# A change to a kernel

A Trainium2 kernel in raw Bass. Each change is traced through the code before it is run; then its result is given, and at the end why.

## The inputs

The reference program's inputs, by name, type and shape:

~~~text
L0_attn_x: float32 [2, 1024, 128]
L0_attn_W_Q: float32 [128, 128]
L0_attn_W_KV: float32 [128, 256]
L0_attn_W1: float32 [128, 128]
L0_attn_b1: float32 [128]
L0_attn_W2: float32 [128, 128]
L0_attn_b2: float32 [128]
L0_ffn_n1_w: float32 [128]
L0_ffn_n2_w: float32 [128]
L0_ffn_wq: float32 [128, 128]
L0_ffn_wk: float32 [128, 128]
L0_ffn_wv: float32 [128, 128]
L0_ffn_wo: float32 [128, 128]
L0_ffn_qn_w: float32 [8]
L0_ffn_kn_w: float32 [8]
L0_ffn_gate_w: float32 [4, 128]
L0_ffn_e0_up: float32 [256, 128]
L0_ffn_e0_down: float32 [128, 256]
L0_ffn_e1_w1: float32 [256, 128]
L0_ffn_e1_w2: float32 [256, 128]
L0_ffn_e1_down: float32 [128, 256]
L0_ffn_e2_l1: float32 [256, 128]
L0_ffn_e2_l2: float32 [256, 256]
L0_ffn_e2_l3: float32 [256, 256]
L0_ffn_e2_l4: float32 [128, 256]
L0_ffn_e3_down: float32 [128, 128]
L0_ffn_e3_up: float32 [256, 128]
L0_ffn_e3_out: float32 [128, 256]
L1_attn_W_K: float32 [16, 64, 128]
L1_attn_W_Q: float32 [16, 64, 128]
L1_attn_W_V: float32 [16, 64, 128]
L1_attn_W_O: float32 [128, 1024]
L1_ffn_Wg: float32 [128, 8]
L1_ffn_W11: float32 [8, 128, 256]
L1_ffn_W12: float32 [8, 128, 256]
L1_ffn_W2: float32 [8, 256, 128]
~~~

## The kernel

This version passes the check below. Parts that the changes do not touch are left out, as marked.

~~~python
from contextlib import ExitStack
import numpy as np
import concourse.bass as bass
from concourse import mybir
F32 = mybir.dt.float32
F32R = mybir.dt.float32r
BF16 = mybir.dt.bfloat16
I32 = mybir.dt.int32
ALU = mybir.AluOpType
ACT = mybir.ActivationFunctionType
AX = mybir.AxisListType
P = 128
B, S, D = 2, 1024, 128
NT = B * S // P
TB = S // P
NC = B * S // 512
# ... lines 17 to 20 left out
CS = 64
# ... lines 22 to 25 left out
HG = 4
QM = 24
M_ZERO = 32
H1, HD1 = 16, 64
# ... lines 30 to 38 left out
def offsets(parts):
    at, out = 0, {}
# ... lines 41 to 45 left out
W1_AT, W1_N = offsets(W1_PARTS)
class Steps:
    def __init__(self, sem, names):
        self.sem, self.names = sem, list(names)
        self.per_trip = len(self.names)
        self.index = {n: i + 1 for i, n in enumerate(self.names)}
    def at(self, name, trip, back=0):
        return trip * self.per_trip + (self.index[name] + self.per_trip * (1 - back))
def program(nc, x_in, w0_in, w1_in, out):
    with ExitStack() as ctx:
        def sb(name, shape, dt=F32):
            return ctx.enter_context(nc.sbuf_tensor(name, shape, dt))
        def sem(name):
            return ctx.enter_context(nc.semaphore(name))
        PS = ctx.enter_context(nc.psum_tensor("PS", [P, 8, 512], F32))
        X = sb("X", [P, NT, D])
        XN = sb("XN", [P, NT, D])
        XT = sb("XT", [P, B * S])
        W0 = sb("W0", [P, W0_N])
        W1 = sb("W1", [P, W1_N])
        ident = sb("ident", [P, P])
        ident_b = sb("ident_b", [P, P], BF16)
        mask_qk = sb("mask_qk", [P, P], BF16)
        mask_kq = sb("mask_kq", [P, P], BF16)
# ... lines 70 to 94 left out
        STN = 3 * P + 2 * P + 2
        st = sb("st", [P, STN])
# ... lines 97 to 108 left out
        taken = [0]
        def area(n):
            taken[0] += n
            assert taken[0] <= 15360, taken
            return arena[:, taken[0] - n:taken[0]]
        QKV = area(NT * 3 * D).rearrange("p (t n) -> p t n", t=NT)
        LO = area(NT * 2 * D).rearrange("p (t n) -> p t n", t=NT)
        tmq = area(TB * P).rearrange("p (t n) -> p t n", t=TB)
        tmk = area(TB * P).rearrange("p (t n) -> p t n", t=TB)
        tmv = area(TB * P).rearrange("p (t n) -> p t n", t=TB)
        Z0 = area(NT * D).rearrange("p (t n) -> p t n", t=NT)
        taken[0] = 0
        Z0T = area(B * S)
        taken[0] = 0
# ... lines 123 to 137 stand in the diff
        qtb = sb("qtb", [P, S], F32R)
# ... lines 139 to 144 stand in the diff
        hss, hsd = ots[:, 0, :], ots[:, 1, :]
        wqkv_n = sb("wqkv_n", [P, 3 * D])
        lg = sb("lg", [P, NT, 8])
        lgm = sb("lgm", [P, NT, 8], I32)
        lgx = sb("lgx", [P, NT])
# ... lines 150 to 156 left out
        def w0(name, lo=0, hi=None):
            a, b = W0_AT[name]
            return W0[:, a + lo:(b if hi is None else a + hi)]
        def w1(name, lo=0, hi=None):
# ... lines 161 to 203 left out
        SWEEP_B = [(c, j) for c in range(2) for j in range(4 * c + 4)]
        NB = len(SWEEP_B)
        LAST = [3, NB - 1]
# ... lines 207 to 215 left out
        a0_pe = Steps(sem("a0_products"), pe_names)
        a0_act = Steps(sem("a0_scalar"), ["qa", "qb"] + [("ex", n, h) for n in range(NB) for h in range(HG)])
        a0_dve = Steps(sem("a0_vector"), ["ka"] + [("mx", h, i) for h in range(HG) for i in range(TB)]
# ... lines 219 to 223 left out
        HU = {}
# ... lines 225 to 243 left out
        seq0 = []
        for u, spec in enumerate(units):
# ... lines 246 to 248 left out
            if spec[0] == ("e3b", 1):
                seq0.append(("dn", 1))
        seq0 += [("dn", 3), ("dn", 2)]
        DOWN = {0: ("e0_down", "e0h"), 1: ("e1_down", "e1v"), 2: ("e2_l4", "e2c"), 3: ("e3_out", "e3b")}
        dn_order = [s[1] for s in seq0 if s[0] == "dn"]
        m0_pe = Steps(sem("m0_products"), seq0)
        m0_act = Steps(sem("m0_scalar"), [("u", u) for u, s in enumerate(units) if s[3] in ("gelu", "silu")])
        dve0 = []
        for kind, u in seq0:
            if kind == "u" and units[u][3] == "silu":
                dve0.append(("sg", u))
            elif kind == "u" and units[u][3] == "times":
                dve0.append(("tm", u))
            elif kind == "dn":
                dve0 += [("ac", u, i) for i in range(4)]
        m0_dve = Steps(sem("m0_vector"), dve0)
# ... lines 265 to 290 stand in the diff
            if m < NM1:
                m1pe += [("u", 2 * m), ("u", 2 * m + 1)]
                m1dve += [("mu", 2 * m), ("mu", 2 * m + 1)]
            if m >= 1:
                m1pe += [("dn", m - 1)]
                m1dve += [("ac", m - 1, i) for i in range(4)]
        m1_pe = Steps(sem("m1_products"), m1pe)
        m1_act = Steps(sem("m1_silu"), [("u", u) for u in range(2 * NM1)])
        m1_dve = Steps(sem("m1_vector"), m1dve)
        m1_pool = Steps(sem("m1_staged"), ["w0", "w1"])
# ... lines 301 to 310 left out
            sem("ttt_out_tanh"), sem("ttt_out_silu"), sem("ttt_out_added"))
        z0_ps, z0_cp, ao_ps, ao_add, xf_tile, xf_ps, xf_cp = (
            sem("z0_turned"), sem("z0_copied"), sem("ao_products"), sem("ao_added"), sem("xf_tile"),
            sem("xf_turned"), sem("xf_copied"))
# ... lines 315 to 320 stand in the diff
            return ap[:, bass.ds(t, n), :]
        block = ctx.enter_context(nc.Block())
        @block.sync
        def _(sp):
            xs = x_in.rearrange("(t p) d -> p t d", p=P)
            sp.dma_start(X[:, 0:TB, :], xs[:, 0:TB, :]).then_inc(x_loaded, 16)
# ... lines 327 to 332 stand in the diff
        @block.gpsimd
        def _(pool):
            count = [0]
            def link(ins):
                count[0] += 1
                ins.then_inc(pool_chain, 1)
                pool.wait_ge(pool_chain, count[0])
            for m in (ident, ident_b):
# ... lines 341 to 343 left out
            for m, sign in ((mask_qk, 1), (mask_kq, -1)):
# ... lines 345 to 362 left out
            def ttt(run):
                with pool.Fori(0, CHUNKS) as c:
                    pool.wait_ge(run.mm, c * run.tm + 1)
                    src = XT[:, :].rearrange("p (b s) -> p b s", b=B)[:, :, bass.ts(c, CS)]
# ... lines 367 to 376 left out
            with pool.Fori(0, B) as b:
                with pool.Fori(0, H0 // HG) as g:
# ... lines 379 to 382 left out
                    def put(tm, at):
                        return tm.rearrange("p t (h n) -> p t h n", h=HG)[:, :, :, at:at + HD0]
                    wait(pool, a0_pe, "tk", trip, 1)
# ... lines 386 to 388 left out
                    wait(pool, a0_pe, "tq2", trip, 1)
                    pool.tensor_copy(put(tmq, 0), heads(QKV, 0))
                    pool.tensor_copy(put(tmq, HD0), heads(QKV, 0))
                    pool.tensor_copy(put(tmq, 2 * HD0), heads(LO, 0))
                    pool.memset(tmq.rearrange("p t (h n) -> p t h n", h=HG)[:, :, :, QM:QM + 1], 0.0)\
                        .then_inc(a0_pool.sem, 1)
                    wait(pool, a0_pe, ("pv", NB - 1), trip, 1)
# ... lines 396 to 412 stand in the diff
                    for dst, name in ((w11_s, "w11"), (w12_s, "w12")):
                        at = W1_AT[name][0] + k * HID
                        ins = pool.tensor_copy(dst[:, k, :], W1[:, bass.ds(ep * (2 * HID) + at, HID)])
                    ins.then_inc(m1_pool.sem, 1)
        @block.scalar
# ... lines 418 to 424 stand in the diff
            act.wait_ge(const_ready, N_CONST)
            def norm(layer):
                act.wait_ge(ln_var[layer], NT)
                act.activation(sd[:, :], mv[:, :, 1], ACT.Sqrt, bias=eps[:, 0:1]).then_inc(ln_sd[layer], 1)
                for c in range(NC):
                    act.wait_ge(xt_ps[layer], c + 1)
                    act.copy(XT[:, c * 512:(c + 1) * 512], PS[:, c, :]).then_inc(xt_done[layer], 1)
            norm(0)
            act.wait_ge(rms_ss[0], NT)
            act.activation(rms_sd[:, :], ssq[:, :], ACT.Sqrt, bias=eps[:, 1:2], scale=1.0 / D)\
# ... lines 435 to 443 left out
            act.activation(hsd, hss, ACT.Sqrt, bias=eps[:, 1:2], scale=1.0 / HD0).then_inc(hroot, 1)
            act.wait_ge(hnorm, 1)
            act.copy(HI.bitcast(F32R), QKV[:, :, 0:2 * D]).then_inc(hhi, 1)
            def ttt(run):
                with act.Fori(0, CHUNKS) as c:
                    act.wait_ge(run.mm, run.pe(c, "kv"))
                    act.copy(kv[:, :, :], PS[:, 0, :].rearrange("p (a n) -> p a n", a=4)).then_inc(run.th, 1)
# ... lines 451 to 484 left out
            for c in range(NC):
                act.wait_ge(z0_ps, c + 1)
                act.copy(Z0T[:, c * 512:(c + 1) * 512], PS[:, c, :]).then_inc(z0_cp, 1)
# ... lines 488 to 494 left out
            def gate(layer, experts):
                act.wait_ge(gl_sub[layer], 1)
                act.activation(ge[:, :, 0:experts], lg[:, :, 0:experts], ACT.Exp).then_inc(gl_exp[layer], 1)
            gate(0, E0)
            with act.Fori(0, NC) as c:
                for u, (name, _, _, then, dst) in enumerate(units):
                    if then not in ("gelu", "silu"):
                        continue
                    wait(act, m0_pe, ("u", u), c)
                    if then == "gelu":
                        act.activation(hid[:, dst, :], PS[:, u % 6, :], ACT.Gelu).then_inc(m0_act.sem, 1)
                    else:
                        act.activation(e1t[:, name[1], :], PS[:, u % 6, :], ACT.Tanh, scale=0.5)\
# ... lines 508 to 537 stand in the diff
                    if u >= 3:
                        wait(act, m1_dve, ("mu", u - 3), ep)
                    else:
                        wait(act, m1_dve, ("mu", max(v for v in range(2 * NM1) if v % 3 == u)), ep, 1)
                    act.activation(GS[:, u % 3, :], PS[:, 2 * (u % 3), :], ACT.Silu).then_inc(m1_act.sem, 1)
        @block.vector
        def _(dve):
            count = [0]
            def link(ins):
# ... lines 547 to 553 stand in the diff
            dve.wait_ge(const_ready, N_CONST)
            def norm(layer):
                for t in range(NT):
                    if layer == 0:
                        dve.wait_ge(x_loaded, 32)
                    link(dve.bn_stats(stats[:, t, :], X[:, t, :]))
                    dve.bn_aggr(mv[:, t, :], stats[:, t, :]).then_inc(ln_var[layer], 1)
                dve.wait_ge(ln_sd[layer], 1)
                link(dve.reciprocal(rstd[:, :], sd[:, :]))
                for t in range(NT):
                    dve.tensor_scalar(XN[:, t, :], X[:, t, :], mv[:, t, 0:1], rstd[:, t:t + 1], ALU.subtract,
                                      ALU.mult).then_inc(ln_done[layer], 1)
# ... lines 566 to 575 left out
            dve.reciprocal(rms_r[:, :], rms_sd[:, :]).then_inc(ln_done[0], 1)
            dve.wait_ge(w0_loaded, 16)
            dve.tensor_scalar(wqkv_n[:, :], w0("wqkv"), w0("n1"), None, ALU.mult).then_inc(qkv_w, 1)
# ... lines 579 to 694 left out
            for c in range(NC):
# ... lines 696 to 702 left out
                xs = X[:, 4 * c:4 * c + 4, :]
                dve.tensor_tensor(xs, PS[:, 2, :].rearrange("p (t n) -> p t n", t=4), xs, ALU.add)\
                    .then_inc(tq_acc, 1)
            with dve.Fori(0, B) as b:
                with dve.Fori(0, H0 // HG) as g:
# ... lines 708 to 710 left out
                    for h in range(HG):
                        for i in range(TB):
                            r = 2 * ((h * TB + i) % 2)
                            wait(dve, a0_pe, ("a", h, i), trip)
                            src = PS[:, r:r + 2, :].rearrange("p a n -> p (a n)")[:, 0:(i + 1) * P]
                            dve.tensor_reduce(tmq[:, i, 32 * h + QM:32 * h + QM + 1], src, AX.X, ALU.max,
                                              negate=True).then_inc(a0_dve.sem, 1)
                    for c in range(2):
# ... lines 719 to 724 left out
                        dst = Z0[:, bass.ds(b * TB + 4 * c, 4), bass.ds(g * (HG * HD0), HG * HD0)]
# ... lines 726 to 729 left out
            for c in range(NC):
                dve.wait_ge(ao_ps, c + 1)
                xs = XN[:, 4 * c:4 * c + 4, M_ZERO:D]
# ... lines 733 to 785 left out
            with dve.Fori(0, NC) as c:
                for kind, u in seq0:
                    if kind == "dn":
                        bank = 6 + dn_order.index(u) % 2
                        wait(dve, m0_pe, ("dn", u), c)
                        for i in range(4):
                            if u != dn_order[0]:
                                wait(dve, m0_dve, ("ac", dn_order[dn_order.index(u) - 1], i), c)
                            xs = X[:, bass.ds(c * 4 + i, 1), M_ZERO:D]
                            dve.scalar_tensor_tensor(
                                xs, PS[:, bank, i * P:i * P + D - M_ZERO].unsqueeze(1),
                                wt0[:, u, bass.ds(c * 4 + i, 1)], xs, ALU.mult, ALU.add).then_inc(m0_dve.sem, 1)
# ... lines 798 to 800 left out
                    if then == "silu":
                        wait(dve, m0_act, ("u", u), c)
                        dve.scalar_tensor_tensor(hid[:, HU[("e1g", m)], :], e1t[:, m, :], 1.0, PS[:, u % 6, :],
                                                 ALU.add, ALU.mult).then_inc(m0_dve.sem, 1)
                    elif then == "times":
                        wait(dve, m0_pe, ("u", u), c)
                        wait(dve, m0_dve, ("sg", 2 + m), c)
                        dve.scalar_tensor_tensor(hid[:, HU[("e1v", m)], :], hid[:, HU[("e1g", m)], :], 0.5,
                                                 PS[:, u % 6, :], ALU.mult, ALU.mult).then_inc(m0_dve.sem, 1)
# ... lines 810 to 850 stand in the diff
                        for u in (2 * m, 2 * m + 1):
                            wait(dve, m1_act, ("u", u), ep)
                            if m >= 2:
                                wait(dve, m1_pe, ("dn", m - 2), ep)
                            dve.tensor_tensor(HB[:, m % 2, u % 2, :], GS[:, u % 3, :], PS[:, 2 * (u % 3) + 1, :],
                                              ALU.mult).then_inc(m1_dve.sem, 1)
                    if m >= 1:
                        k = m - 1
                        wait(dve, m1_pe, ("dn", k), ep)
                        for i in range(4):
                            t = (k % NC) * 4 + i
                            if k >= NC:
                                wait(dve, m1_dve, ("ac", k - NC, i), ep)
                            else:
                                wait(dve, m1_dve, ("ac", k + NC, i), ep, 1)
                            dve.scalar_tensor_tensor(
                                X[:, t, :], PS[:, 6 + k % 2, i * P:(i + 1) * P],
                                wt1[:, bass.ds(ep * 2 + k // NC, 1), t], X[:, t, :], ALU.mult, ALU.add)\
# ... lines 869 to 875 stand in the diff
            pe.wait_ge(const_ready, N_CONST)
            def turn(layer, src, ready, done, first_bank=0):
                for t in range(NT):
                    if ready is not None:
                        pe.wait_ge(ready, t + 1)
                    ins = pe.transpose(PS[:, first_bank + t // 4, (t % 4) * P:(t % 4 + 1) * P], src[:, t, :],
                                       ident[:, :])
# ... lines 883 to 894 left out
            def ttt(run):
# ... lines 896 to 898 left out
                with pe.Fori(0, CHUNKS) as c:
                    pe.wait_ge(run.staged, c + 1)
                    pe.wait_ge(run.ew, c * run.td + 1)
                    wk, wv = w0("wk_ttt"), w0("wv_ttt")
# ... lines 903 to 968 left out
            with pe.Fori(0, B * H0 // HG) as trip:
# ... lines 970 to 980 left out
                for h in range(HG):
                    rows = slice(32 * h, 32 * h + 32)
                    for i in range(TB):
# ... lines 984 to 987 left out
                        for k0 in range(0, (i + 1) * P, 512):
                            k1 = min(k0 + 512, (i + 1) * P)
# ... lines 990 to 999 left out
                def pv(n):
                    c, j = SWEEP_B[n]
                    q0 = max(512 * c, P * j)
                    for h in range(HG):
                        wait(pe, a0_act, ("ex", n, h), trip)
                        ins = pe.matmul(PS[32 * h:32 * h + 32, 6 + c, q0 - 512 * c:512],
                                        tmv[:, j, 32 * h:32 * h + 32], pe_[:, h, n % 2, 0:512 * (c + 1) - q0],
                                        start=(j == 0), stop=(j == 4 * c + 3), skip_group_check=True)
                    ins.then_inc(a0_pe.sem, 1)
# ... lines 1009 to 1014 left out
                for n in range(NB + 1):
                    if n < NB:
                        c, j = SWEEP_B[n]
                        q0 = max(512 * c, P * j)
                        w = 512 * (c + 1) - q0
                        diag = j >= 4 * c
                        for h in range(HG):
# ... lines 1022 to 1026 left out
                            if diag:
                                ins = pe.matmul(PS[:, h, 0:P], ident_b[:, :], mask_kq[:, :], start=False, stop=True,
                                                skip_group_check=True)
# ... lines 1030 to 1035 left out
            pe.wait_ge(a0_dve.sem, a0_dve.at(("zt", 1), B * H0 // HG - 1))
# ... lines 1037 to 1053 left out
            with pe.Fori(0, NC) as c:
                for kind, u in seq0:
                    if kind == "u":
                        name, blocks, rhs, then, dst = units[u]
# ... lines 1058 to 1063 left out
                        for k, (lhs, r) in enumerate(zip(blocks, rhs)):
                            if r is None:
                                src = XT[:, bass.ts(c, 512)]
                            else:
                                made = next(v for v, s_ in enumerate(units) if s_[4] == r)
                                wait(pe, m0_act, ("u", made), c)
                                src = hid[:, r, :]
                            ins = pe.matmul(PS[:, u % 6, :], lhs, src, start=(k == 0), stop=(k == len(blocks) - 1))
                        ins.then_inc(m0_pe.sem, 1)
                    else:
                        wname, src = DOWN[u]
                        place = dn_order.index(u)
                        bank = 6 + place % 2
                        for k in range(2):
                            if u == 1:
                                wait(pe, m0_dve, ("tm", 4 + k), c)
                            else:
                                made = next(v for v, s_ in enumerate(units) if s_[4] == HU[(src, k)])
                                wait(pe, m0_act, ("u", made), c)
                        if place >= 2:
                            wait(pe, m0_dve, ("ac", dn_order[place - 2], 3), c)
                        else:
                            wait(pe, m0_dve, ("ac", dn_order[place + 2], 3), c, 1)
                        for i in range(4):
                            for k in range(2):
                                ins = pe.matmul(PS[:, bank, i * P:i * P + D - M_ZERO],
                                                hid[:, HU[(src, k)], i * P:(i + 1) * P],
                                                w0(wname, k * D + M_ZERO, (k + 1) * D), start=(k == 0), stop=(k == 1))
                        ins.then_inc(m0_pe.sem, 1)
            pe.wait_ge(m0_act.sem, m0_act.at(m0_act.names[-1], NC - 1))
            pe.wait_ge(m0_dve.sem, m0_dve.at(dve0[-1], NC - 1))
            turn(1, XN, ln_done[1], xt_ps[1])
            pe.wait_ge(xt_done[1], NC)
            pe.wait_ge(w1_loaded, 16)
# ... lines 1098 to 1185 stand in the diff
                        k = m // NC
                        if m % NC == 0:
                            pe.wait_ge(m1_pool.sem, ep * 2 + k + 1)
                        for u in (2 * m, 2 * m + 1):
                            half = u % 2
                            if u >= 3:
                                wait(pe, m1_dve, ("mu", u - 3), ep)
                            else:
                                wait(pe, m1_dve, ("mu", max(v for v in range(2 * NM1) if v % 3 == u)), ep, 1)
                            xs = XT[:, (m % NC) * 512:(m % NC + 1) * 512]
                            pe.matmul(PS[:, 2 * (u % 3), :], w11_s[:, k, half * P:(half + 1) * P], xs, start=True,
                                      stop=True)
                            pe.matmul(PS[:, 2 * (u % 3) + 1, :], w12_s[:, k, half * P:(half + 1) * P], xs,
                                      start=True, stop=True).then_inc(m1_pe.sem, 1)
                    if m >= 1:
                        d = m - 1
                        wait(pe, m1_dve, ("mu", 2 * d + 1), ep)
                        if d >= 2:
                            wait(pe, m1_dve, ("ac", d - 2, 3), ep)
                        else:
                            wait(pe, m1_dve, ("ac", NM1 - 2 + d, 3), ep, 1)
                        for i in range(4):
                            for half in range(2):
                                at = W1_AT["w2"][0] + (d // NC) * 2 * D + half * D
# ... lines 1210 to 1257 left out
~~~

## The check

Each version is built for the chip and then run in the instruction-level simulator with its race detector on. The run must end, and the outputs must be finite and agree with the reference within bounds. A version can fail by a data race, a semaphore race, a deadlock, NaN or inf, wrong values, a read of memory that it has not written, or a refusal by the build. The simulator fills memory that was never written with NaN and refuses most reads of bytes that still belong to an earlier tile.

## Change 1, to the kernel above

~~~diff
--- before.py
+++ after.py
@@ -123,15 +123,17 @@
         hid = area(15 * 512).rearrange("p (u n) -> p u n", u=15)
         e1t = area(2 * 512).rearrange("p (u n) -> p u n", u=2)
         taken[0] = 0
-        QH = area(2 * S).rearrange("p (h n) -> p h n", h=2)
-        KH = area(2 * S).rearrange("p (h n) -> p h n", h=2)
-        VH = area(2 * TB * P).rearrange("p (h t n) -> p h t n", h=2, t=TB)
-        ZT = area(2 * S).rearrange("p (b n) -> p b n", b=2)
+        QH = area(B * 2 * S).rearrange("p (b h n) -> p b h n", b=B, h=2)
+        KH = area(B * 2 * S).rearrange("p (b h n) -> p b h n", b=B, h=2)
+        VH = area(B * 2 * TB * (HD1 + 1)).rearrange("p (b h t n) -> p b h t n", b=B, h=2, t=TB)
+        WO = area(H1 * (D + 1)).rearrange("p (h n) -> p h n", h=H1)
         wqk_s = area(2 * P).rearrange("p (a n) -> p a n", a=2)
-        RC = area(2 * 512).rearrange("p (h n) -> p h n", h=2)
         NM = area(2 * TB).rearrange("p (h t) -> p h t", h=2)
+        NMH = area(2 * TB).rearrange("p (h t k) -> p h t k", h=2, k=2)
+        RS = area(16).rearrange("p (c q) -> p c q", c=2)
         w11_s = area(2 * HID).rearrange("p (a n) -> p a n", a=2)
         w12_s = area(2 * HID).rearrange("p (a n) -> p a n", a=2)
+        taken[0] = 0
         GS = area(3 * 512).rearrange("p (u n) -> p u n", u=3)
         HB = area(4 * 512).rearrange("p (m u n) -> p m u n", m=2, u=2)
         qta = sb("qta", [P, S], F32R)
@@ -139,6 +141,7 @@
         kta = sb("kta", [P, S], F32R)
         pe_ = sb("pe_", [P, 4, 2, 512])
         HI = pe_[:, :, :, :].rearrange("p h m n -> p (h m n)").rearrange("p (t n) -> p t n", t=NT)
+        ZT = pe_[:, 2:4, :, :]
         QZT, hq = pe_[:, 0, :, :], pe_[:, 1, :, :]
         ots = sb("ots", [P, 2, 512])
         rz = sb("rz", [P, 2, 16])
@@ -265,26 +268,40 @@
         def unit_freed(u):
             then = units[u][3]
             return (m0_act, ("u", u)) if then == "gelu" else (m0_dve, ("sg", u) if then == "silu" else ("tm", u))
-        pe1, act1, dve1 = [], [], []
-        for b in range(B):
-            pe1 += [("qp", b), ("kp", b), ("vp", b)] + ([("wo", 0)] if b else [])
-            pe1 += [("a", b, h, i) for h in range(2) for i in range(TB)] + [("mr", b, 0), ("mr", b, 1)]
-            for n in range(NB + 1):
-                if n < NB:
-                    pe1 += [("st", b, n, h) for h in range(2)]
-                if n >= 1:
-                    pe1 += [("pv", b, n - 1, h) for h in range(2)]
-            act1 += [("qe", b, 0), ("qe", b, 1), ("ve", b, 0), ("ve", b, 1), ("me", b, 0), ("me", b, 1)]
-            act1 += [("ex", b, n, h) for n in range(NB) for h in range(2)]
-            dve1 += [("ke", b, 0), ("ke", b, 1)] + ([("xa", 0, 0), ("xa", 0, 1)] if b else [])
-            dve1 += [("mx", b, h, i) for h in range(2) for i in range(TB)]
-            dve1 += [(k, b, c, h) for c in range(2) for h in range(2) for k in ("rc", "zt")]
-        pe1 += [("wo", 1)]
-        dve1 += [("xa", 1, 0), ("xa", 1, 1)]
-        a1_pe = Steps(sem("a1_products"), pe1)
-        a1_act = Steps(sem("a1_scalar"), act1)
-        a1_dve = Steps(sem("a1_vector"), dve1)
-        a1_pool = Steps(sem("a1_staged"), ["w"])
+        ROUNDS = B * H1 // 2
+        PIECES = [(c, h, i, k) for c in range(2) for h in range(2) for i in range(4 * c, 4 * c + 4)
+                  for k in range(c + 1)]
+        GROUPS = [range(0, 3), range(3, 6), range(6, 8)]
+        extra = {0: ["q", "k"], 2: ["v"], 3: [("a", 0), ("a", 1)], 4: [("a", p) for p in (2, 3, 4)],
+                 5: [("a", p) for p in (5, 6, 7)], 6: [("a", 8), ("a", 9), ("w", 0, 0)],
+                 7: [("a", 10), ("a", 11), ("w", 0, 1)], 8: [("a", 12), ("a", 13), ("w", 0, 2)],
+                 9: [("mr", 0, 0), ("a", 14), ("a", 15), ("mr", 0, 1)], 10: [("a", p) for p in (16, 17, 18)],
+                 11: [("a", p) for p in (19, 20, 21)],
+                 12: [("a", 22), ("a", 23), ("mr", 1, 0), ("mr", 1, 1), ("w", 1, 0), ("w", 1, 1), ("w", 1, 2)]}
+        ROUND = []
+        for n in range(NB + 1):
+            if n < NB:
+                ROUND += [("st", n, 0), ("st", n, 1)]
+            if n:
+                ROUND += [("pv", n - 1, 0), ("pv", n - 1, 1)]
+            ROUND += extra.get(n, [])
+        FIRST = [r for r in ROUND if r[0] in ("q", "k", "v", "a", "mr")]
+        SECOND = [r for r in ROUND if r not in FIRST]
+        def made(kinds, react):
+            return [x for r in ROUND if r[0] in kinds for x in react(r)]
+        f1_pe = Steps(sem("f1_products"), FIRST)
+        s1_pe = Steps(sem("s1_products"), [r for r in SECOND if r[0] != "w"])
+        w1_pe = Steps(sem("w1_products"), [r for r in SECOND if r[0] == "w"])
+        f1_act = Steps(sem("f1_scalar"), made(("q", "v", "mr"), lambda r: [("me",) + r[1:]] if r[0] == "mr"
+                                              else [(r[0] + "e", 0), (r[0] + "e", 1)]))
+        s1_act = Steps(sem("s1_exp"), made(("st",), lambda r: [("ex",) + r[1:]]))
+        f1_dve = Steps(sem("f1_vector"), made(("k", "a"), lambda r: [("ke", 0), ("ke", 1)] if r == "k" else
+                                              [("mx", r[1])] + ([("cb", PIECES[r[1]][1])] if r[1] in (15, 23) else [])))
+        s1_dve = Steps(sem("s1_vector"), [("oc", c, h) for c in range(2) for h in range(2)])
+        w1_dve = Steps(sem("w1_vector"), made(("w",), lambda r: [("rs",) + r[1:]]
+                                              + [("x", r[1], q) for q in GROUPS[r[2]]]))
+        w1_stage = sem("wqk_staged")
+        W_BANK = {(0, 0): 6, (0, 1): 7, (0, 2): 6, (1, 0): 7, (1, 1): 6, (1, 2): 7}
         NM1 = 2 * NC
         m1pe, m1dve = [], []
         for m in range(NM1 + 1):
@@ -315,6 +332,7 @@
         gl_ps, gl_sub, gl_exp, gl_done = two("gate_logits"), two("gate_shifted"), two("gate_exp"), two("gate_done")
         a0_zero, a1_ones = sem("a0_stacks_cleared"), sem("a1_ones_set")
         x_plus = sem("residual_added")
+        wo_loaded = sem("wo_loaded")
         def wait(e, steps, name, trip, back=0):
             e.wait_ge(steps.sem, steps.at(name, trip, back))
         def tiles(ap, t, n=1):
@@ -327,6 +345,13 @@
             sp.dma_start(X[:, TB:NT, :], xs[:, TB:NT, :]).then_inc(x_loaded, 16)
             sp.dma_start(W0[:, :], w0_in).then_inc(w0_loaded, 16)
             sp.dma_start(W1[:, :], w1_in).then_inc(w1_loaded, 16)
+            sp.wait_ge(m0_pe.sem, m0_pe.at(seq0[-1], NC - 1))
+            wo_pairs = WO[0:HD1].rearrange("p (m h) n -> p h m n", h=2)
+            lo, hi = W1_AT["wo"]
+            for h in range(2):
+                sp.dma_start(wo_pairs[:, h, :, 0:D],
+                             w1_in[h * HD1:(h + 1) * HD1, lo:hi].rearrange("p (m n) -> p m n", n=D))\
+                    .then_inc(wo_loaded, 16)
             sp.wait_ge(m1_dve.sem, m1_dve.at(("ac", NM1 - 1, 3), E1 // 2 - 1))
             sp.dma_start(out.rearrange("(t p) d -> p t d", p=P), X[:, :, :]).then_inc(stored, 16)
             sp.wait_ge(stored, 16)
@@ -396,17 +421,19 @@
                     pool.tensor_copy(put(tmv, 0), heads(QKV, 2 * D)).then_inc(a0_pool.sem, 1)
             pool.wait_ge(m0_pe.sem, m0_pe.at(seq0[-1], NC - 1))
             pool.wait_ge(m0_dve.sem, m0_dve.at(dve0[-1], NC - 1))
-            link(pool.memset(VH[:, :, :, HD1:P], 1.0))
-            pool.memset(KH[HD1:HD1 + 1, :, :], 1.0).then_inc(a1_ones, 1)
+            link(pool.memset(VH[:, :, :, :, HD1:HD1 + 1], 1.0))
+            link(pool.memset(WO[:, :, D:D + 1], 0.0))
+            link(pool.memset(WO[HD1:HD1 + 1, :, :], 0.0))
+            link(pool.memset(WO[HD1:HD1 + 1, :, D:D + 1], 1.0))
+            pool.memset(KH[HD1:HD1 + 1, :, :, :], 1.0).then_inc(a1_ones, 1)
             pool.wait_ge(a1_ones, 1)
             pool.wait_ge(w1_loaded, 16)
             with pool.Fori(0, H1 // 2) as hp:
-                wait(pool, a1_pe, ("kp", 1), hp, 1)
+                wait(pool, f1_pe, "k", hp * 2 + 1, 2)
                 for a, name in enumerate(("wq", "wk")):
                     at = W1_AT[name][0]
                     ins = pool.tensor_copy(wqk_s[:, a, :], W1[:, bass.ds(hp * P + at, P)])
-                ins.then_inc(a1_pool.sem, 1)
-            pool.wait_ge(a1_pe.sem, a1_pe.at(("wo", 1), H1 // 2 - 1))
+                ins.then_inc(w1_stage, 1)
             with pool.Fori(0, E1 // 2) as ep:
                 for k in range(2):
                     wait(pool, m1_pe, ("u", NM1 * (k + 1) - 1), ep, 1)
@@ -418,7 +445,8 @@
         def _(act):
             act.sem_inc(a0_act.sem, a0_act.per_trip)
             act.sem_inc(m0_act.sem, m0_act.per_trip)
-            act.sem_inc(a1_act.sem, a1_act.per_trip)
+            act.sem_inc(f1_act.sem, f1_act.per_trip)
+            act.sem_inc(s1_act.sem, s1_act.per_trip)
             act.sem_inc(m1_act.sem, m1_act.per_trip)
             act.sem_inc(ttt_fast.th, 1)
             act.sem_inc(ttt_full.th, 1)
@@ -508,30 +536,41 @@
                             .then_inc(m0_act.sem, 1)
             norm(1)
             gate(1, E1)
-            with act.Fori(0, H1 // 2) as hp:
-                for b in range(B):
-                    for h in range(2):
-                        wait(act, a1_pe, ("qp", b), hp)
-                        act.copy(QH[0:HD1, h, :], PS[h * HD1:(h + 1) * HD1, 4:6, :].rearrange("p a n -> p (a n)"))\
-                            .then_inc(a1_act.sem, 1)
-                    wait(act, a1_pe, ("vp", b), hp)
-                    for half in range(2):
-                        act.copy(VH[:, :, 4 * half:4 * half + 4, 0:HD1],
-                                 PS[:, half, :].rearrange("p (t h n) -> p h t n", t=4, h=2))\
-                            .then_inc(a1_act.sem, 1)
-                    for h in range(2):
-                        wait(act, a1_pe, ("mr", b, h), hp)
-                        act.copy(QH[HD1:HD1 + 1, h, :],
-                                 PS[0:1, 4 + 2 * h:6 + 2 * h, :].rearrange("p a n -> p (a n)"))\
-                            .then_inc(a1_act.sem, 1)
-                    for n, (c, j) in enumerate(SWEEP_B):
+            def do_round(s, b, second=True, first=True):
+                nb = 1 - b
+                for r in ROUND:
+                    if r[0] == "st" and second:
+                        _, n, h = r
+                        c, j = SWEEP_B[n]
                         w = 512 * (c + 1) - max(512 * c, P * j)
+                        wait(act, s1_pe, r, s)
+                        if n >= 2:
+                            wait(act, s1_pe, ("pv", n - 2, h), s)
+                        act.activation(pe_[:, h, n % 2, 0:w], PS[:, h, 0:w], ACT.Exp, scale=HD1 ** -0.5)\
+                            .then_inc(s1_act.sem, 1)
+                    elif r == "q" and first:
+                        wait(act, f1_pe, "q", s + 1)
                         for h in range(2):
-                            wait(act, a1_pe, ("st", b, n, h), hp)
-                            if n >= 2:
-                                wait(act, a1_pe, ("pv", b, n - 2, h), hp)
-                            act.activation(pe_[:, h, n % 2, 0:w], PS[:, (2 * n + h) % 4, 0:w], ACT.Exp,
-                                           scale=HD1 ** -0.5).then_inc(a1_act.sem, 1)
+                            act.copy(QH[0:HD1, nb, h, :],
+                                     PS[h * HD1:(h + 1) * HD1, 4:6, :].rearrange("p a n -> p (a n)"))\
+                                .then_inc(f1_act.sem, 1)
+                    elif r == "v" and first:
+                        wait(act, f1_pe, "v", s + 1)
+                        for half in range(2):
+                            act.copy(VH[:, nb, :, 4 * half:4 * half + 4, 0:HD1],
+                                     PS[:, 4 + half, :].rearrange("p (t h n) -> p h t n", t=4, h=2))\
+                                .then_inc(f1_act.sem, 1)
+                    elif r[0] == "mr" and first:
+                        _, c, h = r
+                        wait(act, f1_pe, r, s + 1)
+                        act.copy(QH[HD1:HD1 + 1, nb, h, 512 * c:512 * (c + 1)], PS[0:1, 7 - h, :])\
+                            .then_inc(f1_act.sem, 1)
+            do_round(-1, 1, second=False)
+            with act.Fori(0, H1 // 2 - 1) as hp:
+                do_round(hp * 2, 0)
+                do_round(hp * 2 + 1, 1)
+            do_round(ROUNDS - 2, 0)
+            do_round(ROUNDS - 1, 1, first=False)
             with act.Fori(0, E1 // 2) as ep:
                 for u in range(2 * NM1):
                     wait(act, m1_pe, ("u", u), ep)
@@ -547,7 +586,7 @@
                 count[0] += 1
                 ins.then_inc(dve_chain, 1)
                 dve.wait_ge(dve_chain, count[0])
-            for s in (a0_dve, m0_dve, a1_dve, m1_dve):
+            for s in (a0_dve, m0_dve, f1_dve, s1_dve, w1_dve, m1_dve):
                 dve.sem_inc(s.sem, s.per_trip)
             dve.sem_inc(ttt_fast.ew, 1)
             dve.sem_inc(ttt_full.ew, 1)
@@ -810,41 +849,57 @@
             dve.wait_ge(m0_dve.sem, m0_dve.at(dve0[-1], NC - 1))
             norm(1)
             gate(1, E1, wt1)
-            with dve.Fori(0, H1 // 2) as hp:
-                def add_out(b):
-                    wait(dve, a1_pe, ("wo", b), hp)
-                    for half in range(2):
-                        xs = X[:, TB * b + 4 * half:TB * b + 4 * half + 4, :]
-                        dve.tensor_tensor(xs, PS[:, 2 + half, :].rearrange("p (t n) -> p t n", t=4), xs, ALU.add)\
-                            .then_inc(a1_dve.sem, 1)
-                for b in range(B):
-                    for h in range(2):
-                        wait(dve, a1_pe, ("kp", b), hp)
-                        dve.tensor_copy(KH[0:HD1, h, :],
-                                        PS[h * HD1:(h + 1) * HD1, 6:8, :].rearrange("p a n -> p (a n)"))\
-                            .then_inc(a1_dve.sem, 1)
-                    if b:
-                        add_out(0)
-                    for h in range(2):
-                        for i in range(TB):
-                            r = 2 * ((h * TB + i) % 2)
-                            wait(dve, a1_pe, ("a", b, h, i), hp)
-                            src = PS[:, r:r + 2, :].rearrange("p a n -> p (a n)")[:, 0:(i + 1) * P]
-                            dve.tensor_reduce(NM[:, h, i:i + 1], src, AX.X, ALU.max, negate=True)\
-                                .then_inc(a1_dve.sem, 1)
-                    for c in range(2):
+            def do_round(s, b, second=True, first=True):
+                for r in ROUND:
+                    if r[0] == "pv" and r[1] in LAST and second:
+                        _, n, h = r
+                        c = LAST.index(n)
+                        wait(dve, s1_pe, r, s)
+                        wait(dve, w1_pe, ("w", c, 2), s, 1)
+                        dve.tensor_copy(ZT[0:HD1 + 1, h, c, :], PS[0:HD1 + 1, 2 + h, :]).then_inc(s1_dve.sem, 1)
+                    elif r[0] == "w" and second:
+                        _, c, g = r
+                        bank = W_BANK[(c, g)]
+                        lo, n = GROUPS[g][0], len(GROUPS[g])
+                        wait(dve, w1_pe, r, s)
+                        if (c, g) == (0, 0):
+                            wait(dve, w1_dve, ("x", 1, 7), s, 1)
+                        view = PS[:, bank, 0:n * (D + 1)].rearrange("p (q n) -> p q n", q=n)
+                        dve.reciprocal(RS[:, c, lo:lo + n], view[:, :, D]).then_inc(w1_dve.sem, 1)
+                        wait(dve, w1_dve, ("rs", c, g), s)
+                        for q in GROUPS[g]:
+                            t = TB * b + 4 * c + q // 2
+                            if q % 2:
+                                wait(dve, w1_dve, ("x", c, q - 1), s)
+                            dve.scalar_tensor_tensor(X[:, t, :], view[:, q - lo, 0:D], RS[:, c, q:q + 1], X[:, t, :],
+                                                     ALU.mult, ALU.add).then_inc(w1_dve.sem, 1)
+                    elif r == "k" and first:
+                        wait(dve, f1_pe, "k", s + 1)
                         for h in range(2):
-                            bank = 4 + 2 * c + h
-                            wait(dve, a1_pe, ("pv", b, LAST[c], h), hp)
-                            if c:
-                                wait(dve, a1_dve, ("zt", b, 0, h), hp)
-                            dve.reciprocal(RC[0:HD1, h, :], PS[HD1:P, bank, :]).then_inc(a1_dve.sem, 1)
-                            wait(dve, a1_dve, ("rc", b, c, h), hp)
-                            dve.tensor_tensor(ZT[h * HD1:(h + 1) * HD1, b, c * 512:(c + 1) * 512],
-                                              PS[0:HD1, bank, :], RC[0:HD1, h, :], ALU.mult)\
-                                .then_inc(a1_dve.sem, 1)
-                add_out(1)
-            dve.wait_ge(a1_dve.sem, a1_dve.at(("xa", 1, 1), H1 // 2 - 1))
+                            dve.tensor_copy(KH[0:HD1, 1 - b, h, :],
+                                            PS[h * HD1:(h + 1) * HD1, 6:8, :].rearrange("p a n -> p (a n)"))\
+                                .then_inc(f1_dve.sem, 1)
+                    elif r[0] == "a" and first:
+                        p = r[1]
+                        c, h, i, k = PIECES[p]
+                        w = min(512, (i + 1) * P - 512 * k)
+                        wait(dve, f1_pe, r, s + 1)
+                        dst = NMH[:, h, i - 4, k:k + 1] if c else NM[:, h, i:i + 1]
+                        if p == 8:
+                            wait(dve, f1_dve, ("cb", 1), s + 1, 1)
+                        dve.tensor_reduce(dst, PS[:, 4 + p % 2, 0:w], AX.X, ALU.max, negate=True)\
+                            .then_inc(f1_dve.sem, 1)
+                        if p in (15, 23):
+                            wait(dve, f1_dve, ("mx", p), s + 1)
+                            dve.tensor_tensor(NM[:, h, 4:8], NMH[:, h, :, 0], NMH[:, h, :, 1], ALU.min)\
+                                .then_inc(f1_dve.sem, 1)
+            do_round(-1, 1, second=False)
+            with dve.Fori(0, H1 // 2 - 1) as hp:
+                do_round(hp * 2, 0)
+                do_round(hp * 2 + 1, 1)
+            do_round(ROUNDS - 2, 0)
+            do_round(ROUNDS - 1, 1, first=False)
+            dve.wait_ge(w1_dve.sem, w1_dve.at(("x", 1, 7), ROUNDS - 1))
             with dve.Fori(0, E1 // 2) as ep:
                 for m in range(NM1 + 1):
                     if m < NM1:
@@ -869,7 +924,7 @@
                                 .then_inc(m1_dve.sem, 1)
         @block.tensor
         def _(pe):
-            for s in (a0_pe, m0_pe, a1_pe, m1_pe):
+            for s in (a0_pe, m0_pe, f1_pe, s1_pe, w1_pe, m1_pe):
                 pe.sem_inc(s.sem, s.per_trip)
             pe.sem_inc(ttt_fast.mm, 1)
             pe.sem_inc(ttt_full.mm, 1)
@@ -1098,88 +1153,114 @@
             gate(1, w1("gate"), E1)
             pe.wait_ge(gl_sub[1], 1)
             pe.wait_ge(a1_ones, 1)
-            with pe.Fori(0, H1 // 2) as hp:
-                def out_product(b):
-                    wait(pe, a1_dve, ("zt", b, 1, 1), hp)
-                    wait(pe, a1_act, ("ex", b, NB - 1, 1), hp)
-                    for t in range(TB):
-                        ins = pe.matmul(PS[:, 2 + t // 4, (t % 4) * P:(t % 4 + 1) * P],
-                                        ZT[:, b, t * P:(t + 1) * P],
-                                        W1[:, bass.ds(hp * P + W1_AT["wo"][0], P)], start=True, stop=True)
-                    ins.then_inc(a1_pe.sem, 1)
-                for b in range(B):
-                    before = (("zt", 1, 1, 1), hp, 1) if b == 0 else (("zt", 0, 1, 1), hp, 0)
-                    pe.wait_ge(a1_pool.sem, hp + 1)
-                    wait(pe, a1_dve, *before)
-                    for a in range(2):
+            pe.wait_ge(wo_loaded, 32)
+            def do_round(s, b, hp, next_hp, second=True, first=True):
+                nb = 1 - b
+                for r in ROUND:
+                    if r[0] == "st" and second:
+                        _, n, h = r
+                        c, j = SWEEP_B[n]
+                        q0 = max(512 * c, P * j)
+                        w = 512 * (c + 1) - q0
+                        if n in (0, 4):
+                            wait(pe, f1_act, ("me", c, h), s)
+                        if n:
+                            wait(pe, s1_act, ("ex", n - 1, h), s)
+                        else:
+                            wait(pe, s1_act, ("ex", NB - 1, h), s, 1)
+                        ins = pe.matmul(PS[:, h, 0:w], KH[0:HD1 + 1, b, h, j * P:(j + 1) * P],
+                                        QH[0:HD1 + 1, b, h, q0:q0 + w], start=True, stop=True)
+                        if j >= 4 * c:
+                            ins = pe.matmul(PS[:, h, 0:P], ident_b[:, :], mask_kq[:, :], start=False, stop=True,
+                                            skip_group_check=True)
+                        ins.then_inc(s1_pe.sem, 1)
+                    elif r[0] == "pv" and second:
+                        _, n, h = r
+                        c, j = SWEEP_B[n]
+                        q0 = max(512 * c, P * j)
+                        if n == 0:
+                            wait(pe, s1_dve, ("oc", 1, h), s, 1)
+                        elif j == 0:
+                            wait(pe, s1_dve, ("oc", 0, h), s)
+                        wait(pe, s1_act, ("ex", n, h), s)
+                        pe.matmul(PS[0:HD1 + 1, 2 + h, q0 - 512 * c:512], VH[:, b, h, j, :],
+                                  pe_[:, h, n % 2, 0:512 * (c + 1) - q0], start=(j == 0), stop=(j == 4 * c + 3))\
+                            .then_inc(s1_pe.sem, 1)
+                    elif r[0] == "w" and second:
+                        _, c, g = r
+                        wait(pe, s1_dve, ("oc", c, 1), s)
+                        if g == 2:
+                            wait(pe, w1_dve, ("x", c, 2), s)
+                        elif first and c == 0:
+                            wait(pe, f1_dve, ("ke", 1), s + 1)
+                        elif first:
+                            wait(pe, f1_act, ("me", 1, g), s + 1)
+                        elif c == 0:
+                            wait(pe, w1_dve, ("x", 1, 7), s, 1)
+                        else:
+                            wait(pe, w1_dve, ("x", 0, 7), s)
+                        lo = GROUPS[g][0]
+                        for q in GROUPS[g]:
+                            t, h = q // 2, q % 2
+                            ins = pe.matmul(PS[:, W_BANK[(c, g)], (q - lo) * (D + 1):(q - lo + 1) * (D + 1)],
+                                            ZT[0:HD1 + 1, h, c, t * P:(t + 1) * P],
+                                            WO[0:HD1 + 1, bass.ds(hp * 2 + h, 1), :], start=True, stop=True)
+                        ins.then_inc(w1_pe.sem, 1)
+                    elif r in ("q", "k") and first:
+                        a = ("q", "k").index(r)
+                        if a == 0:
+                            pe.wait_ge(w1_stage, next_hp + 1)
+                            wait(pe, f1_dve, ("mx", 23), s + 1, 1)
+                        else:
+                            wait(pe, w1_dve, ("x", 1, 7), s, 1)
+                            if not second:
+                                pe.wait_ge(gl_sub[1], 1)
                         for c in range(2):
-                            x0 = b * S + c * 512
+                            x0 = nb * S + c * 512
                             ins = pe.matmul(PS[:, 4 + 2 * a + c, :], wqk_s[:, a, :], XT[:, x0:x0 + 512], start=True,
                                             stop=True)
-                        ins.then_inc(a1_pe.sem, 1)
-                    before = (("ex", 1, NB - 1, 1), hp, 1) if b == 0 else (("ex", 0, NB - 1, 1), hp, 0)
-                    wait(pe, a1_act, *before)
-                    for t in range(TB):
-                        x0 = b * S + t * P
-                        ins = pe.matmul(PS[:, t // 4, (t % 4) * P:(t % 4 + 1) * P], XT[:, x0:x0 + P],
-                                        W1[:, bass.ds(hp * P + W1_AT["wv"][0], P)], start=True, stop=True)
-                    ins.then_inc(a1_pe.sem, 1)
-                    if b:
-                        out_product(0)
-                    wait(pe, a1_act, ("ve", b, 1), hp)
-                    if b:
-                        wait(pe, a1_dve, ("xa", 0, 1), hp)
-                    else:
-                        wait(pe, a1_dve, ("xa", 1, 1), hp, 1)
-                    for h in range(2):
-                        wait(pe, a1_act, ("qe", b, h), hp)
-                        wait(pe, a1_dve, ("ke", b, h), hp)
-                        for i in range(TB):
-                            n = h * TB + i
-                            r = 2 * (n % 2)
-                            if n >= 2:
-                                wait(pe, a1_dve, ("mx", b, (n - 2) // TB, (n - 2) % TB), hp)
-                            for k0 in range(0, (i + 1) * P, 512):
-                                k1 = min(k0 + 512, (i + 1) * P)
-                                pe.matmul(PS[:, r + k0 // 512, 0:k1 - k0], QH[0:HD1, h, i * P:(i + 1) * P],
-                                          KH[0:HD1, h, k0:k1], start=True, stop=True)
-                            pe.matmul(PS[:, r + i // 4, (i % 4) * P:(i % 4 + 1) * P], ident_b[:, :], mask_qk[:, :],
-                                      start=False, stop=True, skip_group_check=True).then_inc(a1_pe.sem, 1)
-                    for h in range(2):
-                        wait(pe, a1_dve, ("mx", b, h, TB - 1), hp)
-                        for i in range(TB):
-                            ins = pe.transpose(PS[0:1, 4 + 2 * h + i // 4, (i % 4) * P:(i % 4 + 1) * P],
-                                               NM[:, h, i:i + 1], ident[:, :])
-                        ins.then_inc(a1_pe.sem, 1)
-                    wait(pe, a1_act, ("me", b, 1), hp)
-                    def pv(n, h):
-                        c, j = SWEEP_B[n]
-                        q0 = max(512 * c, P * j)
-                        wait(pe, a1_act, ("ex", b, n, h), hp)
-                        pe.matmul(PS[:, 4 + 2 * c + h, q0 - 512 * c:512], VH[:, h, j, :],
-                                  pe_[:, h, n % 2, 0:512 * (c + 1) - q0], start=(j == 0),
-                                  stop=(j == 4 * c + 3)).then_inc(a1_pe.sem, 1)
-                    for n in range(NB + 1):
-                        if n < NB:
-                            c, j = SWEEP_B[n]
-                            q0 = max(512 * c, P * j)
-                            w = 512 * (c + 1) - q0
-                            diag = j >= 4 * c
-                            for h in range(2):
-                                bank = (2 * n + h) % 4
-                                if n >= 2:
-                                    wait(pe, a1_act, ("ex", b, n - 2, h), hp)
-                                ins = pe.matmul(PS[:, bank, 0:w], KH[0:HD1 + 1, h, j * P:(j + 1) * P],
-                                                QH[0:HD1 + 1, h, q0:q0 + w], start=True, stop=True)
-                                if diag:
-                                    ins = pe.matmul(PS[:, bank, 0:P], ident_b[:, :], mask_kq[:, :], start=False,
-                                                    stop=True, skip_group_check=True)
-                                ins.then_inc(a1_pe.sem, 1)
-                        if n >= 1:
-                            for h in range(2):
-                                pv(n - 1, h)
-                out_product(1)
-            pe.wait_ge(a1_dve.sem, a1_dve.at(("xa", 1, 1), H1 // 2 - 1))
+                        ins.then_inc(f1_pe.sem, 1)
+                    elif r == "v" and first:
+                        wait(pe, f1_act, ("qe", 1), s + 1)
+                        for t in range(TB):
+                            x0 = nb * S + t * P
+                            ins = pe.matmul(PS[:, 4 + t // 4, (t % 4) * P:(t % 4 + 1) * P], XT[:, x0:x0 + P],
+                                            W1[:, bass.ds(next_hp * P + W1_AT["wv"][0], P)], start=True, stop=True)
+                        ins.then_inc(f1_pe.sem, 1)
+                    elif r[0] == "a" and first:
+                        p = r[1]
+                        c, h, i, k = PIECES[p]
+                        w = min(512, (i + 1) * P - 512 * k)
+                        if p == 0:
+                            wait(pe, f1_dve, ("ke", 1), s + 1)
+                        if p < 2:
+                            wait(pe, f1_act, ("ve", p), s + 1)
+                        else:
+                            wait(pe, f1_dve, ("mx", p - 2), s + 1)
+                        ins = pe.matmul(PS[:, 4 + p % 2, 0:w], QH[0:HD1, nb, h, i * P:(i + 1) * P],
+                                        KH[0:HD1, nb, h, 512 * k:512 * k + w], start=True, stop=True)
+                        if k == c:
+                            ins = pe.matmul(PS[:, 4 + p % 2, w - P:w], ident_b[:, :], mask_qk[:, :], start=False,
+                                            stop=True, skip_group_check=True)
+                        ins.then_inc(f1_pe.sem, 1)
+                    elif r[0] == "mr" and first:
+                        _, c, h = r
+                        wait(pe, f1_dve, ("cb", h) if c else ("mx", 3 + 4 * h), s + 1)
+                        if c:
+                            wait(pe, f1_act, ("me", 0, h), s + 1)
+                        elif second:
+                            wait(pe, w1_dve, ("x", 0, 5 if h == 0 else 7), s)
+                        for i in range(4):
+                            ins = pe.transpose(PS[0:1, 7 - h, i * P:(i + 1) * P], NM[:, h, 4 * c + i:4 * c + i + 1],
+                                               ident[:, :])
+                        ins.then_inc(f1_pe.sem, 1)
+            do_round(-1, 1, None, 0, second=False)
+            with pe.Fori(0, H1 // 2 - 1) as hp:
+                do_round(hp * 2, 0, hp, hp)
+                do_round(hp * 2 + 1, 1, hp, hp + 1)
+            do_round(ROUNDS - 2, 0, H1 // 2 - 1, H1 // 2 - 1)
+            do_round(ROUNDS - 1, 1, H1 // 2 - 1, None, first=False)
+            pe.wait_ge(w1_dve.sem, w1_dve.at(("x", 1, 7), ROUNDS - 1))
             with pe.Fori(0, E1 // 2) as ep:
                 for m in range(NM1 + 1):
                     if m < NM1:
~~~

### Trace

1. The diff in order.
 - Arena: QH and KH gain a batch index, VH narrows to 65 columns, WO, NMH and RS are new, RC goes, and GS/HB return to offset 0. ZT moves to `pe_[:, 2:4]`.
 - Steps: the a1_* counters become f1_*, s1_*, w1_* and `w1_stage`, ordered by ROUND.
 - sync: two WO loads and `wo_loaded`.
 - gpsimd: memsets of VH, WO and KH; staging of wqk_s; the wait on the last `("wo", 1)` is removed.
 - scalar, vector, tensor: `do_round`, with banks 0-1 for scores, 2-3 for values, and 4-7 for the next round's projections, maxima and output products.

2. Arena sizes in fp32 columns. QH is 0-4096, KH 4096-8192, VH 2·2·8·65 = 2080 to 10272, WO 16·129 = 2064 to 12336, wqk_s to 12592, NM to 12608, NMH to 12624, RS to 12640. With HID = 256, w11_s and w12_s end at 13664, below 15360. NMH's 16 columns split as h=2, t=4, k=2. The sizes fit.

3. Does the WO load hit live bytes? SP waits only on m0_pe. WO at 10272-12336 lies beyond hid (0-7680) and e1t (7680-8704), and covers old tmq, tmk and the start of tmv. PE consumed those in the a0 loop and waits for a0's last `zt` before m0, so m0_pe's last count follows them. The VH and KH memsets do touch hid/e1t bytes, but gpsimd waits for both m0_pe and m0_dve. Closed.

4. Who writes each WO byte that is read? Rows 0-63, columns 0-127 come from the two DMAs. Column 128 gets 0 on all rows; row 64 gets 0, then column 128 gets 1. The last three are linked in sequence. PE waits `a1_ones` and `wo_loaded` 32, the sum of both loads. Slot 2m+h holds rows h·64 onward of w1's pair m, matching `hp * 2 + h`. The zero column and the DMA columns are disjoint.

5. Counter arithmetic. NB = 12 and LAST = [3, 11]. For trip T, an event completes at T·per_trip + index + per_trip, the initial `sem_inc` supplying one trip. Prologue s = -1 uses f1 trip 0. Its `wait(pe, w1_dve, ("x", 1, 7), s, 1)` gives -22 + 22 + 0 = 0, met at once. The gpsimd staging wait at hp = 1 is trip 3 back 2, so trip 1's k, the last reader of the pair-0 weights. PE asks `next_hp + 1`; the largest is 8, which eight staging trips supply.

6. Do emission orders match the lists? f1_act: qe, qe, ve, ve, me(0,0), me(0,1), me(1,0), me(1,1), as act meets ROUND. f1_dve: ke, ke, mx 0-15, cb 0, mx 16-23, cb 1; PIECES 15 and 23 belong to heads 0 and 1. w1_dve: rs then its x entries per group, 22 per round. s1_dve: oc at pv 3 and pv 11. They agree, and each semaphore has one incrementing engine.

7. Banks 4 and 5. q waits mx 23 of the preceding trip; vector completes mx 22 before it. v waits `("qe", 1)`. a 0 waits ve 0 (bank 4), a 1 waits ve 1 (bank 5), and a p waits mx p-2. Each overwrite follows the last read.

8. Banks 6 and 7 in a middle round. k waits x(1,7) of s-1. w(0,0) and w(0,1) wait ke 1. w(0,2) reuses bank 6 after x(0,2). mr(0,0) takes bank 7 after x(0,5), the end of w(0,1); mr(0,1) takes bank 6 after x(0,7). mr(1,h) waits me(0,h). w(1,0) waits me(1,0) on bank 7, w(1,1) waits me(1,1) on bank 6, and w(1,2) waits x(1,2). In the final round without `first`, w(0,0) and w(0,1) wait x(1,7) of the round before, and w(1,*) wait x(0,7). No unordered pair of engines appears in a bank.

9. Banks 0-3. st n waits ex n-1 on the same bank, and n = 0 waits ex 11 of the previous round. pv 0 waits oc(1,h) of s-1 and pv 4 waits oc(0,h). The start matmul of each `pv` group covers all 512 columns; later ones accumulate on all or part of them, which the Trainium skill's PSUM page allows because bits set by the first write make later writes add.

10. Can act overwrite QH[nb] while PE still reads it? Act waits f1_pe `q` of trip s+1, issued after every st of round s-1. The Trainium skill's TensorE page says matmuls complete in program order, so that count covers those reads. The same argument closes KH by `k` and VH by `v`. For pe_, ex n waits pv n-2; ex 0 and 1 wait st, which follows pv 10 and 11 of the previous round.

11. Same-engine vector hazards. cb waits mx p; mx 8 waits the previous cb 1 before rewriting NMH. Reciprocal waits the previous x(1,7), and each x waits rs. Odd q waits x q-1 on the same X tile, q = 3 across groups included. X from trip s-2 is covered by the rs count. ZT half c is overwritten only after the previous w(c,2). NM rewrites follow f1_pe counts that come after its transposes.

12. Deadlock? All three engines walk ROUND in one order and each wait names an earlier entry. At n = 12, a 22 needs mx 20, mr(1,1) needs cb 1 after mx 23, and w(1,0) needs oc(1,1) from pv 11 placed before the extras. Each is produced without a later PE event.

13. Values. Column 128 of each 129-wide product is the row-64 sum times 1, so RS is the reciprocal of the softmax sum per query and head; columns 0-127 get nothing from row 64. The sum is nonzero because the maximum is folded into QH row 64 against KH's ones. cb takes the min of negated maxima, which is right. For i = 5, k = 1, w = 256 and the mask lands on 128-256, the diagonal block.

14. Operands. Three products take 387 columns, inside a 512-column bank. Row shifts go from 0 or 64. The moving operand `WO[0:HD1 + 1, bass.ds(hp * 2 + h, 1), :]` is [65, 1, 129] against a [128, 129] output; element counts agree, and the printed lines show no check on rank. The five-index VH memset has evenly stepped dims (1040, 520, 65) that fold into one.

15. The removed gpsimd wait: w11_s and w12_s now fill early, at 12640-13664, over old tmv and Z0, both dead before m0's end, and over no attention buffer. GS and HB overlay QH and KH, but PE starts m1 only after x(1,7) of the last round, which follows oc, pv and st. GS follows m1_pe, HB follows GS.

16. The riskiest new access is the sharing of banks 6 and 7 among k, mr and w; the x and me waits of step 8 close it. The remaining doubt is the builder's handling of the size-one middle dim. A pass is forecast.

Verdict before the run: it passes the check (chance of passing: 82 in 100).

### Result

The version failed with a data race.

~~~text
PsumBankConflict: PSUM bank conflict (core 0): PE WRITE(PS) and the earlier Activation READ(PS) both use PSUM bank 7, partitions 0-31, and nothing orders them: the earlier instruction is Activation instruction #624 and engine PE is only synchronized with Activation instructions through #623.
Prior Instruction I-902 : ACT TensorCopy wait:S[f1_products]>=61 out=[dt.float32@arena_set+983552:[[15360, 1], [1, 512]]] in=[dt.float32@PS_set+3584:[[4096, 1], [1, 512]]]  update:S[f1_scalar]++1
Current Instruction I-5243 :  PE Matmult out=[dt.float32@PS_set+3584:[[4096, 128], [1, 512]]] in=[dt.float32@XT_set+1536:[[2048, 128], [1, 512]], dt.float32@arena_set+12464:[[15360, 128], [1, 128]]] start_tensor_calc=True stop_tensor_calc=True tile_size=(128, 128) tile_position=(0, 0)  update:S[f1_products]++1
~~~

## Trying a fix

Activation #624 waits f1_products>=61: 31 preset plus index 30, so trip 0's `("mr", 1, 0)`. It copies bank 7 into QH row 64. The PE write reads XT at 1536, which is S + 512: round 0's `k`, c = 1. `st` 0 waits only `("me", 0, h)`, hence #623. The change has `k` wait `("x", 1, 7)` of s - 1. In later rounds that follows w(1,0) and w(1,1), which wait the `me` copies. The prologue has no w products, so in round 0 the count 22 is already preset and nothing orders either copy. `k` itself can wait `("me", 1, 1)` of trip s; scalar makes it after `("me", 1, 0)`, so it frees bank 7 too. At `k` it covers every round without holding `st` 0 or `q`.

~~~diff
--- before.py
+++ after.py
@@ -1214,4 +1214,5 @@
                         else:
                             wait(pe, w1_dve, ("x", 1, 7), s, 1)
+                            wait(pe, f1_act, ("me", 1, 1), s)
                             if not second:
                                 pe.wait_ge(gl_sub[1], 1)
~~~

Round 0's `k` waits f1_scalar 16, reached after both trip 0 copies; the prologue waits 8, the preset. Later `qe` increments are uncounted but follow the counted ones on scalar. The copy depends only on an earlier `mr`, so no cycle appears. Banks 6 and 7 have no other prologue reader left open. The build evidently accepts the WO operand. Later rounds, the drain round and the values remain unrun, so a hidden second fault is the main risk. Chance of passing: 85 in 100.

The patched version passed the check.

The run confirms that waiting for `me(1,1)` of trip 0 orders the prologue's copies before round 0's `k`, and the check found no second fault; the patched version was not run on a chip. The patch cures the fault. It gives up only the overlap of those copies with that `k`. From round 1 on the wait is redundant, so one wait between PE's prologue and its `Fori` would also do.

## Why change 1 failed

The rule comes from the Trainium skill's PSUM page: accesses by two engines to one bank and quadrant must be ordered, reads included. Before the change, PE waited for `("me", b, 1)` directly after the `mr` transposes, ahead of every later write to banks 4-7. The change dropped that wait and left the order to the `w` products. A chip does not arbitrate; an overlap raises `PSUM_COLLISION` and can corrupt the read.

The trace in hindsight. Step 8 went wrong. It examined "a middle round" and the final one, then concluded "No unordered pair of engines appears in a bank." It took "k waits x(1,7) of s-1" as covering the banks' previous users, which holds only when round s-1 ran its second half. Step 5 had computed that this wait is met at once for s = -1, but the sum was not repeated for s = 0. Listing PE's f1_act waits from the prologue's `mr` to the `k` of round 0 would have shown none later than `me(0,1)`.

Step 15 has a smaller slip: GS and HB take columns 0 to 3584, which overlay only QH (0-4096), not KH. Step 8 also says that in the final round `w(1,*)` wait x(0,7); `w(1,2)` takes the `g == 2` branch and waits x(1,2), which does no harm since `w(1,0)` before it has waited x(0,7). Step 16 repeated step 8's error. Its doubt about the size-one middle dim was unfounded: the patched version keeps that operand and passes.

To carry over. When a change software-pipelines a loop with a prologue that skips half a round, evaluate each bank-reuse wait in the first full round with its initial credit. If it is met at once, check that another wait covers the other engines' last accesses to that bank in the prologue.
